# A change to a kernel

A Trainium2 kernel in raw Bass. Each change is traced through the code before it is run; then its result is given, and at the end why.

## The inputs

From the reference program:

~~~python
kernel_name = 'mk_cond_resid_d2_seqx_r2_8d22db'
~~~

The reference program's inputs, by name, type and shape:

~~~text
x: float32 [64, 128, 2048]
cond_128: float32 [64, 128]
fside_S_0: float32 [128]
L0_cond_weight: float32 [128, 32, 9]
L0_cond_c_weight: float32 [128, 128]
L1_cond_W0: float32 [128, 128]
L1_cond_b0: float32 [128]
L1_cond_W1: float32 [128, 128]
L1_cond_b1: float32 [128]
L1_cond_W2: float32 [128, 8]
L1_cond_b2: float32 [8]
L1_cond_weight: float32 [8, 128, 128, 1]
L1_cond_bias_k: float32 [8, 128]
~~~

## The kernel

This version passes the check below.

~~~python
from contextlib import ExitStack
import concourse.bass as bass
from concourse import mybir
F32 = mybir.dt.float32
F32R = mybir.dt.float32r
ALU = mybir.AluOpType
ACT = mybir.ActivationFunctionType
AX = mybir.AxisListType
P = 128
PH = 4
U = 4
Q = 32
DMA = 16
AHEAD = 4
LAG = 2
MIX_LATE = 2
OFFSETS = (0, 1, 4, 5, 8, 9, 2, 3, 6, 7, 10, 11)
def after(sample, lag):
    n, k = sample
    return n + (k + lag) // U, (k + lag) % U
def number(sample):
    n, k = sample
    return n * U + k
def done(sample, each=1, lag=0):
    n, k = sample
    return n * (U * each) + (k + 1 + lag) * each
def buf(sample):
    return sample[1] % 2
def uses(sample):
    n, k = sample
    return n * (U // 2) + k // 2
def at_least(eng, sem, value):
    if isinstance(value, int) and value <= 0:
        return
    eng.wait_ge(sem, value)
def cond_resid_kernel(nc, x, cond, bias, conv_w, ctx_w, w0, b0, w1, b1, w2, b2, mix_w, mix_b, out):
    NS, C, T = x.shape
    CG, K = conv_w.shape[1:]
    G = C // CG
    NK = mix_b.shape[0]
    N = T // PH
    M = K + PH - 1
    ROUNDS = NS // U
    PC = NK + 1
    CONV, MIX = 3 * M, 3 * G
    STEPS = CONV + MIX
    assert C == P and CG == Q and G == PH and N == 512 and K == 2 * PH + 1 and NS % U == 0
    assert NK * NS == 512 and LAG * (G - 1) < MIX + 1
    with ExitStack() as stack:
        def sb(name, shape, dt=F32):
            return stack.enter_context(nc.sbuf_tensor(name, shape, dt))
        def sem(name):
            return stack.enter_context(nc.semaphore(name))
        def two(make, name, *args):
            return [make(f"{name}{k}", *args) for k in range(2)]
        x_in = two(sb, "x_in", [P, T])
        x_ph = two(sb, "x_ph", [P, PH, N])
        x_hi = two(sb, "x_hi", [P, PH, N + 2], F32R)
        x_lo = two(sb, "x_lo", [P, PH, N + 2], F32R)
        def x_inner(tile):
            return tile[:, :, 1:N + 1]
        def x_halo(tile):
            return tile[:, :, 0:N + 2:N + 1]
        def x_at(tile, rows, m):
            return tile[rows, m % PH, m // PH:m // PH + N]
        y_hi = [sb(f"y_hi{k}", [P, G, N], F32R) for k in range(U)]
        y_lo = [sb(f"y_lo{k}", [P, G, N], F32R) for k in range(U)]
        z_out = two(sb, "z_out", [P, T])
        par = [sb(f"par{k}", [P, PC]) for k in range(U)]
        mix_prod = sb("mix_prod", [P, NK, P])
        mix_sum_f = sb("mix_sum_f", [P, P])
        mix_f = sb("mix_f", [P, P])
        mix_parts = two(sb, "mix_parts", [P, 2, P], F32R)
        mix_rep = two(sb, "mix_rep", [P, G, 2, P], F32R)
        mix_dram = [nc.dram_tensor(f"mix_dram{k}", [P, 2, P], F32, kind="Internal").ap() for k in range(2)]
        cw_hi = sb("cw_hi", [P, M, P], F32R)
        cw_lo = sb("cw_lo", [P, M, P], F32R)
        cw_nat = sb("cw_nat", [P, CG, K])
        wt_hi = sb("wt_hi", [P, K, Q], F32R)
        wt_lo = sb("wt_lo", [P, K, Q], F32R)
        ctxw_nat = sb("ctxw_nat", [P, P])
        cond_nat = sb("cond_nat", [NS, P])
        cond_t = sb("cond_t", [P, NS])
        ctxw_t = sb("ctxw_t", [P, P])
        w0_sb = sb("w0_sb", [P, P])
        w1_sb = sb("w1_sb", [P, P])
        w2_sb = sb("w2_sb", [P, NK])
        b2_sb = sb("b2_sb", [1, NK])
        cols = sb("cols", [P, 3])
        mixb_sb = sb("mixb_sb", [NK, P])
        mixw_nat = z_out[0][:, 0:NK * P].rearrange("o (k i) -> o k i", k=NK)
        mixw_t = sb("mixw_t", [P, NK, P])
        h1 = sb("h1", [P, NS])
        h2 = sb("h2", [P, NS])
        ident = sb("ident", [P, P])
        ones = sb("ones", [NS, P])
        spare = sb("spare", [1, 2])
        top = sb("top", [NS, 1])
        ntop = sb("ntop", [NS, 1])
        expd = sb("expd", [NS, NK])
        total = sb("total", [NS, 1])
        inv = sb("inv", [NS, 1])
        att = sb("att", [NS, NK])
        mixb_t = sb("mixb_t", [P, NK])
        aggb_prod = z_out[1][:, 0:NS * NK].rearrange("p (s k) -> p s k", k=NK)
        att_diag = z_out[1][0:NS, 1024:1024 + NS * NK].rearrange("p (s k) -> p s k", k=NK)
        ctx_c = sb("ctx_c", [P, NS])
        agg_b = sb("agg_b", [P, NS])
        table = sb("table", [P, NS, PC])
        ps = stack.enter_context(nc.psum_tensor("ps", [P, 8, 512], F32))
        y_ps = ps[:, 0:G, :]
        z_ps = ps[:, G:G + PH, :]
        wt_ps = ps[:, 0, 0:K * Q].rearrange("p (k o) -> p k o", k=K)
        cond_loaded = sem("cond_loaded")
        mlp_loaded = sem("mlp_loaded")
        mixw_loaded = sem("mixw_loaded")
        conv_w_loaded = sem("conv_w_loaded")
        ident_made = sem("ident_made")
        consts_made = sem("consts_made")
        cw_cleared = sem("cw_cleared")
        halos_cleared = sem("halos_cleared")
        taps_turned = sem("taps_turned")
        wt_split = sem("wt_split")
        cw_hi_placed = sem("cw_hi_placed")
        cw_lo_placed = sem("cw_lo_placed")
        cond_turned = sem("cond_turned")
        cond_copied = sem("cond_copied")
        mixw_turned = sem("mixw_turned")
        mixw_copied = sem("mixw_copied")
        mlp_mm = sem("mlp_mm")
        mlp_act = sem("mlp_act")
        soft = sem("soft")
        ctx_mm = sem("ctx_mm")
        ctx_made = sem("ctx_made")
        ctx_mix_mm = sem("ctx_mix_mm")
        att_mm = sem("att_mm")
        table_made = sem("table_made")
        x_loaded = two(sem, "x_loaded")
        x_split_ph = sem("x_split_ph")
        x_first_split = sem("x_first_split")
        x_first_half = sem("x_first_half")
        x_hi_made = sem("x_hi_made")
        x_lo_made = sem("x_lo_made")
        y_ready = sem("y_ready")
        y_hi_made = sem("y_hi_made")
        y_lo_made = sem("y_lo_made")
        par_made = sem("par_made")
        par_first = sem("par_first")
        prod_made = sem("prod_made")
        mix_sum = sem("mix_sum")
        mix_hi_made = sem("mix_hi_made")
        mix_made = sem("mix_made")
        mix_stored = two(sem, "mix_stored")
        mix_loaded = two(sem, "mix_loaded")
        z_ready = sem("z_ready")
        z_read = sem("z_read")
        z_last_read = two(sem, "z_last_read")
        z_stored = two(sem, "z_stored")
        def exists(sample):
            n, _ = sample
            return not isinstance(n, int) or 0 <= n < ROUNDS
        def is_sample(s, b):
            return isinstance(s[0], int) and number(s) == b
        def pipeline(eng, slot):
            last = ROUNDS - 1
            for s in range(2 * U):
                slot((s // U, s % U))
            with eng.Fori(2, last) as n:
                for k in range(U):
                    slot((n, k))
            for s in range(U * last, NS + 3):
                slot((s // U, s % U))
        def y_at(s):
            return z_ps if is_sample(s, 1) else y_ps
        def z_at(s):
            return y_ps if is_sample(s, NS - 2) else z_ps
        block = stack.enter_context(nc.Block())
        @block.sync
        def _(sp):
            def ahead(*values):
                for v in values:
                    if not isinstance(v, int):
                        sp.compute_val(v)
                return values
            def load(s):
                if not exists(s):
                    return
                b, taken = ahead(number(s), done(s, lag=-2))
                at_least(sp, x_split_ph, taken)
                sp.dma_start(x_in[buf(s)][:, :], x[b, :, :]).then_inc(x_loaded[buf(s)], DMA)
            def store_mix(s):
                if not exists(s):
                    return
                b = buf(s)
                made, taken = ahead(done(s), DMA * G * uses(s))
                sp.wait_ge(mix_made, made)
                at_least(sp, mix_loaded[b], taken)
                sp.dma_start(mix_dram[b][:, :, :], mix_parts[b][:, :, :].bitcast(F32)).then_inc(mix_stored[b], DMA)
            def load_mix(s):
                if not exists(s):
                    return
                b = buf(s)
                stored, mixed = ahead(DMA * (uses(s) + 1), done(s, PH, lag=-2))
                sp.wait_ge(mix_stored[b], stored)
                at_least(sp, z_ready, mixed)
                for r in range(PH):
                    sp.dma_start(mix_rep[b][Q * r:Q * r + Q, :, :, :].bitcast(F32).rearrange("c g h o -> c g (h o)"),
                                 mix_dram[b].rearrange("(g c) h o -> c g (h o)", g=G)).then_inc(mix_loaded[b], DMA)
            def store(s):
                if not exists(s) or is_sample(s, NS - 1):
                    return
                b, read = ahead(number(s), done(s, 2))
                sp.wait_ge(z_read, read)
                sp.dma_start(out[b, :, :], z_out[buf(s)][:, :]).then_inc(z_stored[buf(s)], DMA)
            sp.dma_start(cw_nat[:, :, :], conv_w[:, :, :]).then_inc(conv_w_loaded, DMA)
            load((0, 0))
            sp.dma_start(mixw_nat[:, :, :], mix_w.rearrange("k o i a -> o k (i a)")).then_inc(mixw_loaded, DMA)
            load((0, 1))
            load((0, 2))
            load((0, 3))
            def slot(s):
                load_mix(after(s, -1))
                store(after(s, -3))
                load(after(s, AHEAD))
                store_mix(s)
            pipeline(sp, slot)
            for h in range(2):
                sp.wait_ge(z_last_read[h], 2)
                sp.dma_start(out[NS - 1, :, h * (T // 2):(h + 1) * (T // 2)],
                             z_out[(NS - 1) % 2][:, h * (T // 2):(h + 1) * (T // 2)]).then_inc(z_stored[(NS - 1) % 2], DMA)
            sp.wait_ge(z_stored[0], DMA * (NS // 2))
            sp.wait_ge(z_stored[1], DMA * (NS // 2 + 1))
        @block.tensor
        def _(pe):
            pe.wait_ge(ident_made, 2)
            pe.wait_ge(conv_w_loaded, DMA)
            for k in range(K):
                for g in range(G):
                    rows = slice(Q * g, Q * g + Q)
                    mm = pe.matmul(wt_ps[rows, k, :], cw_nat[rows, :, k], ident[rows, rows],
                                   start=True, stop=k != K // 2)
                if k == K // 2:
                    for g in range(G):
                        rows = slice(Q * g, Q * g + Q)
                        mm = pe.matmul(wt_ps[rows, k, :], ident[rows, rows], ident[rows, rows],
                                       start=False, stop=True)
            mm.then_inc(taps_turned, 1)
            def keep_warm(times):
                for _ in range(times):
                    pe.matmul(ps[:, 3, 0:P], ident[:, :], ident[:, :], start=True, stop=True)
            def third_layer():
                pe.wait_ge(mlp_act, 2)
                pe.wait_ge(consts_made, 1)
                pe.matmul(ps[0:NS, 5, 0:NK], h2[:, :], w2_sb[:, :], start=True, stop=False)
                pe.matmul(ps[0:NS, 5, 0:NK], ones[0:1, 0:NS], b2_sb[:, :], start=False, stop=True).then_inc(mlp_mm, 1)
            def attention():
                pe.wait_ge(soft, 6)
                pe.wait_ge(mixw_copied, 1)
                pe.matmul(ps[:, 7, :], ones[:, :], att_diag.rearrange("p s k -> p (s k)"),
                          start=True, stop=True).then_inc(att_mm, 1)
            def context():
                pe.wait_ge(cond_copied, 3)
                pe.matmul(ps[:, 4, 0:NS], ctxw_t[:, :], cond_t[:, :], start=True, stop=True).then_inc(ctx_mm, 1)
            def context_mixed():
                pe.wait_ge(ctx_made, 1)
                for k in range(NK):
                    mm = pe.matmul(ps[:, 6, k * NS:(k + 1) * NS], mixw_t[:, k, :], ctx_c[:, :], start=True, stop=True)
                mm.then_inc(ctx_mix_mm, 1)
            between = {4: third_layer, 20: context, 23: attention, 29: context_mixed}
            def conv_step(s, g, i):
                if not exists(s):
                    return
                rows = slice(Q * g, Q * g + Q)
                if i == 0:
                    if g == 0:
                        if is_sample(s, 0):
                            pe.wait_ge(x_first_half, 1)
                        else:
                            pe.wait_ge(x_hi_made, done(s))
                    if is_sample(s, 1):
                        if g == 0:
                            pe.wait_ge(table_made, 2)
                    elif is_sample(s, 2):
                        pe.wait_ge(y_lo_made, g + 1)
                    elif not is_sample(s, 0):
                        pe.wait_ge(y_lo_made, done(s, G, lag=-2) + g + 1)
                if g == 0 and i == M and is_sample(s, 0):
                    pe.wait_ge(x_hi_made, 1)
                if g == 0 and i == 2 * M:
                    pe.wait_ge(x_lo_made, done(s))
                if i < 2 * M:
                    m, w, xx = OFFSETS[i // 2], (cw_hi, cw_lo)[i % 2], x_hi
                else:
                    m, w, xx = OFFSETS[i - 2 * M], cw_hi, x_lo
                mm = pe.matmul(y_at(s)[:, g, :], w[rows, m, :], x_at(xx[buf(s)], rows, m),
                               start=i == 0, stop=i == CONV - 1)
                if i == CONV - 1:
                    mm.then_inc(y_ready, 1)
            def mix_step(s, r, i):
                if not exists(s):
                    return
                rows = slice(Q * r, Q * r + Q)
                if i == 0:
                    if r == 0:
                        pe.wait_ge(mix_loaded[buf(s)], DMA * G * (uses(s) + 1))
                    if is_sample(s, 0):
                        pe.wait_ge(y_lo_made, G + r + 1)
                    elif is_sample(s, NS - 2):
                        pe.wait_ge(y_lo_made, G * (NS - 1) + r + 1)
                    elif is_sample(s, NS - 1):
                        if r % 2 == 0:
                            pe.wait_ge(z_read, 2 * (NS - 3) + r // 2 + 1)
                        if r == 0:
                            pe.wait_ge(y_lo_made, G * NS)
                    elif r % 2 == 0:
                        pe.wait_ge(z_read, done(s, 2, lag=-2) + r // 2 + 1)
                if i < 2 * G:
                    g, h, yy = i // 2, i % 2, y_hi
                else:
                    g, h, yy = i - 2 * G, 0, y_lo
                mm = pe.matmul(z_at(s)[:, r, :], mix_rep[buf(s)][rows, g, h, :], yy[s[1]][rows, g, :],
                               start=i == 0, stop=i == MIX - 1)
                if i == MIX - 1:
                    mm.then_inc(z_ready, 1)
            def steps(s):
                if isinstance(s[0], int) and number(s) < MIX_LATE:
                    return CONV
                if isinstance(s[0], int) and number(s) >= NS:
                    return MIX
                return CONV + MIX
            def step(s, t, i):
                if steps(s) == MIX:
                    mix_step(after(s, -MIX_LATE), t, i)
                elif i < CONV:
                    conv_step(s, t, i)
                else:
                    mix_step(after(s, -MIX_LATE), t, i - CONV)
            def slot(s):
                for i in range(steps(s)):
                    if is_sample(s, 0) and i in between:
                        between[i]()
                    for t in range(PH):
                        if i >= LAG * t:
                            step(s, t, i - LAG * t)
                        elif not is_sample(s, 0):
                            step(after(s, -1), t, i - LAG * t + steps(after(s, -1)))
            keep_warm(2)
            pe.wait_ge(cond_loaded, DMA * 3)
            pe.transpose(ps[:, 4, 0:NS], cond_nat[:, :], ident[0:NS, 0:NS])
            pe.transpose(ps[:, 4, 3 * P:3 * P + NK], mixb_sb[:, :], ident[0:NK, 0:NK])
            pe.transpose(ps[:, 4, P:2 * P], ctxw_nat[:, :], ident[:, :]).then_inc(cond_turned, 1)
            pe.wait_ge(mixw_loaded, DMA)
            for k in range(NK // 2):
                pe.transpose(ps[:, 6, k * P:k * P + P], mixw_nat[:, k, :], ident[:, :])
            pe.wait_ge(mlp_loaded, DMA * 7)
            pe.wait_ge(cond_copied, 1)
            pe.matmul(ps[:, 5, 0:NS], w0_sb[:, :], cond_t[:, :], start=True, stop=True).then_inc(mlp_mm, 1)
            for k in range(NK // 2, NK):
                mm = pe.transpose(ps[:, 7, (k - NK // 2) * P:(k - NK // 2) * P + P], mixw_nat[:, k, :], ident[:, :])
            mm.then_inc(mixw_turned, 1)
            pe.wait_ge(mlp_act, 1)
            pe.matmul(ps[:, 5, 0:NS], w1_sb[:, :], h1[:, :], start=True, stop=True).then_inc(mlp_mm, 1)
            keep_warm(4)
            pe.wait_ge(cw_hi_placed, PH)
            pe.wait_ge(cw_lo_placed, PH)
            pe.wait_ge(halos_cleared, 4)
            pipeline(pe, slot)
        @block.scalar
        def _(act):
            def split_phases(s):
                if not exists(s):
                    return
                act.wait_ge(x_loaded[buf(s)], DMA * (uses(s) + 1))
                at_least(act, x_lo_made, done(s, lag=-2))
                nc.scalar.activation(x_ph[buf(s)][:, :, :], x_in[buf(s)][:, :].rearrange("c (n q) -> c q n", q=PH),
                                     ACT.Copy).then_inc(x_split_ph, 1)
            def split_half(h):
                pair = slice(2 * h, 2 * h + 2)
                return nc.scalar.activation(x_ph[0][:, pair, :],
                                            x_in[0][:, :].rearrange("c (n q) -> c q n", q=PH)[:, pair, :], ACT.Copy)
            def round_y(s, g):
                if not exists(s):
                    return
                act.wait_ge(y_ready, done(s, G, lag=-1) + g + 1)
                if g == 0:
                    at_least(act, z_ready, done(s, PH, lag=-U))
                nc.scalar.activation(y_hi[s[1]][:, g, :], y_at(s)[:, g, :], ACT.Copy).then_inc(y_hi_made, 1)
            def take_z(s, h):
                if not exists(s) or is_sample(s, NS - 1):
                    return
                act.wait_ge(z_ready, done(s, PH, lag=-1) + 2 * h + 2)
                if h == 0:
                    act.wait_ge(par_made, done(s))
                    at_least(act, z_stored[buf(s)], DMA * uses(s))
                pair = slice(2 * h, 2 * h + 2)
                nc.scalar.activation(z_out[buf(s)][:, :].rearrange("c (n q) -> c n q", q=PH)[:, :, pair],
                                     z_at(s)[:, pair, :].rearrange("c q n -> c n q"),
                                     ACT.Identity, bias=par[s[1]][:, NK:NK + 1]).then_inc(z_read, 1)
            for to, of, loaded in (
                (cond_nat[:, :], cond[:, :], cond_loaded),
                (ctxw_nat[:, :], ctx_w[:, :], cond_loaded),
                (mixb_sb[:, :], mix_b[:, :], cond_loaded),
                (w0_sb[:, :], w0[:, :], mlp_loaded),
                (cols[:, 1:2], b0.rearrange("(c a) -> c a", a=1), mlp_loaded),
                (w1_sb[:, :], w1[:, :], mlp_loaded),
                (cols[:, 2:3], b1.rearrange("(c a) -> c a", a=1), mlp_loaded),
                (w2_sb[:, :], w2[:, :], mlp_loaded),
                (b2_sb[:, :], b2.rearrange("(a k) -> a k", a=1), mlp_loaded),
                (cols[:, 0:1], bias.rearrange("(c a) -> c a", a=1), mlp_loaded),
            ):
                act.dma_start(to, of).then_inc(loaded, DMA)
            act.wait_ge(consts_made, 1)
            nc.scalar.activation(spare[0:1, 0:1], ones[0:1, 0:1], ACT.Gelu)
            act.wait_ge(x_loaded[0], DMA)
            split_half(0).then_inc(x_first_split, 1)
            act.wait_ge(mlp_loaded, DMA * 7)
            act.wait_ge(mlp_mm, 1)
            nc.scalar.activation(h1[:, :], ps[:, 5, 0:NS], ACT.Gelu, bias=cols[:, 1:2]).then_inc(mlp_act, 1)
            split_half(1).then_inc(x_split_ph, 1)
            act.wait_ge(mlp_mm, 2)
            nc.scalar.activation(h2[:, :], ps[:, 5, 0:NS], ACT.Gelu, bias=cols[:, 2:3]).then_inc(mlp_act, 1)
            nc.scalar.activation(spare[0:1, 1:2], ones[0:1, 0:1], ACT.Exp)
            act.wait_ge(soft, 2)
            nc.scalar.activation(expd[:, :], ps[0:NS, 5, 0:NK], ACT.Exp, bias=ntop[:, 0:1]).then_inc(mlp_act, 1)
            split_phases((0, 1))
            def slot(s):
                take_z(after(s, -3), 0)
                take_z(after(s, -3), 1)
                split_phases(after(s, 2))
                for g in range(G):
                    round_y(s, g)
            pipeline(act, slot)
            act.wait_ge(par_made, NS)
            act.wait_ge(z_stored[(NS - 1) % 2], DMA * (NS // 2 - 1))
            act.wait_ge(z_ready, PH * (NS - 1) + 2)
            for h in range(2):
                n = slice(h * (N // 2), (h + 1) * (N // 2))
                nc.scalar.activation(z_out[(NS - 1) % 2][:, :].rearrange("c (n q) -> c n q", q=PH)[:, n, 0:2],
                                     z_ps[:, 0:2, n].rearrange("c q n -> c n q"),
                                     ACT.Identity, bias=par[U - 1][:, NK:NK + 1]).then_inc(z_last_read[h], 1)
        @block.vector
        def _(dve):
            def round_x(s):
                if not exists(s):
                    return
                dve.wait_ge(x_split_ph, done(s))
                at_least(dve, y_ready, done(s, G, lag=-2))
                nc.vector.tensor_copy(x_inner(x_hi[buf(s)]), x_ph[buf(s)][:, :, :]).then_inc(x_hi_made, 1)
            def rest_x(s):
                if not exists(s):
                    return
                dve.wait_ge(x_hi_made, done(s))
                nc.vector.tensor_tensor(x_inner(x_lo[buf(s)]), x_ph[buf(s)][:, :, :],
                                        x_inner(x_hi[buf(s)]).bitcast(F32), ALU.subtract).then_inc(x_lo_made, 1)
            def rest_y(s, g):
                if not exists(s):
                    return
                dve.wait_ge(y_hi_made, done(s, G, lag=-1) + g + 1)
                if g == 0:
                    at_least(dve, z_ready, done(s, PH, lag=-U))
                nc.vector.tensor_tensor(y_lo[s[1]][:, g, :], y_at(s)[:, g, :], y_hi[s[1]][:, g, :].bitcast(F32),
                                        ALU.subtract).then_inc(y_lo_made, 1)
            dve.wait_ge(taps_turned, 1)
            nc.vector.tensor_copy(wt_hi[:, :, :], wt_ps).then_inc(wt_split, 1)
            dve.wait_ge(wt_split, 1)
            nc.vector.tensor_tensor(wt_lo[:, :, :], wt_ps, wt_hi[:, :, :].bitcast(F32),
                                    ALU.subtract).then_inc(wt_split, 1)
            dve.wait_ge(cond_turned, 1)
            nc.vector.tensor_copy(cond_t[:, :], ps[:, 4, 0:NS]).then_inc(cond_copied, 1)
            dve.wait_ge(wt_split, 2)
            dve.wait_ge(cw_cleared, 2)
            for r in range(PH):
                nc.vector.tensor_copy(cw_lo[:, r:r + K, Q * r:Q * r + Q], wt_lo[:, :, :].bitcast(F32)
                                      ).then_inc(cw_lo_placed, 1)
            dve.wait_ge(x_first_split, 1)
            nc.vector.tensor_copy(x_inner(x_hi[0])[:, 0:2, :], x_ph[0][:, 0:2, :]).then_inc(x_first_half, 1)
            dve.wait_ge(x_split_ph, 1)
            nc.vector.tensor_copy(x_inner(x_hi[0])[:, 2:4, :], x_ph[0][:, 2:4, :]).then_inc(x_hi_made, 1)
            dve.wait_ge(mlp_mm, 3)
            nc.vector.tensor_reduce(top[:, :], ps[0:NS, 5, 0:NK], AX.X, ALU.max).then_inc(soft, 1)
            dve.wait_ge(soft, 1)
            nc.vector.tensor_scalar(ntop[:, :], top[:, :], -1.0, None, ALU.mult).then_inc(soft, 1)
            dve.wait_ge(x_first_half, 1)
            rest_x((0, 0))
            dve.wait_ge(mlp_act, 3)
            nc.vector.tensor_reduce(total[:, :], expd[:, :], AX.X, ALU.add).then_inc(soft, 1)
            dve.wait_ge(soft, 3)
            nc.vector.reciprocal(inv[:, :], total[:, :]).then_inc(soft, 1)
            dve.wait_ge(soft, 4)
            nc.vector.tensor_scalar(att[:, :], expd[:, :], inv[:, 0:1], None, ALU.mult).then_inc(soft, 1)
            nc.vector.tensor_copy(ctxw_t[:, :], ps[:, 4, P:2 * P]).then_inc(cond_copied, 1)
            nc.vector.tensor_copy(mixb_t[:, :], ps[:, 4, 3 * P:3 * P + NK]).then_inc(cond_copied, 1)
            dve.wait_ge(mixw_turned, 1)
            nc.vector.tensor_copy(mixw_t[:, :, :].rearrange("i k o -> i (k o)"),
                                  ps[:, 6:8, :].rearrange("i b n -> i (b n)")).then_inc(mixw_copied, 1)
            dve.wait_ge(soft, 5)
            nc.vector.tensor_tensor(att_diag, ident[0:NS, 0:NS].unsqueeze(2).broadcast_to([NS, NS, NK]),
                                    att[:, :].unsqueeze(1).broadcast_to([NS, NS, NK]), ALU.mult).then_inc(soft, 1)
            dve.wait_ge(ctx_mm, 1)
            nc.vector.tensor_scalar(ctx_c[:, :], ps[:, 4, 0:NS], cols[:, 0:1], None, ALU.add).then_inc(ctx_made, 1)
            dve.wait_ge(att_mm, 1)
            nc.vector.tensor_copy(table[:, :, 0:NK], ps[:, 7, :].rearrange("p (s k) -> p s k", k=NK)
                                  ).then_inc(table_made, 1)
            dve.wait_ge(ctx_mix_mm, 1)
            nc.vector.tensor_tensor(aggb_prod, ps[:, 6, :].rearrange("p (k s) -> p s k", k=NK),
                                    mixb_t[:, :].unsqueeze(1).broadcast_to([P, NS, NK]),
                                    ALU.add).then_inc(table_made, 1)
            round_x((0, 1))
            rest_x((0, 1))
            def finish_table():
                dve.wait_ge(table_made, 2)
                nc.vector.tensor_tensor(aggb_prod, aggb_prod, table[:, :, 0:NK], ALU.mult).then_inc(table_made, 1)
                dve.wait_ge(table_made, 3)
                nc.vector.tensor_reduce(agg_b[:, :], aggb_prod, AX.X, ALU.add).then_inc(table_made, 1)
                dve.wait_ge(table_made, 4)
                nc.vector.tensor_tensor(table[:, :, NK:NK + 1].rearrange("p s a -> p (s a)"), agg_b[:, :],
                                        ctx_c[:, :], ALU.add).then_inc(table_made, 1)
            def slot(s):
                if not is_sample(s, 0):
                    round_x(after(s, 1))
                    rest_x(after(s, 1))
                for g in range(G):
                    rest_y(s, g)
                if is_sample(s, 0):
                    finish_table()
            pipeline(dve, slot)
            dve.wait_ge(par_made, NS)
            dve.wait_ge(z_stored[(NS - 1) % 2], DMA * (NS // 2 - 1))
            dve.wait_ge(z_ready, PH * NS)
            for h in range(2):
                n = slice(h * (N // 2), (h + 1) * (N // 2))
                nc.vector.tensor_scalar(z_out[(NS - 1) % 2][:, :].rearrange("c (n q) -> c n q", q=PH)[:, n, 2:4],
                                        z_ps[:, 2:4, n].rearrange("c q n -> c n q"),
                                        par[U - 1][:, NK:NK + 1], None, ALU.add).then_inc(z_last_read[h], 1)
        @block.gpsimd
        def _(pool):
            nc.gpsimd.memset(ident[:, :], 0.0).then_inc(ident_made, 1)
            pool.wait_ge(ident_made, 1)
            nc.gpsimd.affine_select(out=ident[:, :], in_=ident[:, :], compare_op=ALU.not_equal, fill=1.0,
                                    base=0, pattern=[[-1, P]], channel_multiplier=1).then_inc(ident_made, 1)
            nc.gpsimd.memset(ones[:, :], 1.0).then_inc(consts_made, 1)
            for part in (cw_hi, cw_lo):
                nc.gpsimd.memset(part[:, :, :].bitcast(F32), 0.0).then_inc(cw_cleared, 1)
            for part in (x_hi, x_lo):
                for k in range(2):
                    nc.gpsimd.memset(x_halo(part[k]).bitcast(F32), 0.0).then_inc(halos_cleared, 1)
            pool.wait_ge(wt_split, 1)
            pool.wait_ge(cw_cleared, 1)
            for r in range(PH):
                nc.gpsimd.tensor_copy(cw_hi[:, r:r + K, Q * r:Q * r + Q], wt_hi[:, :, :].bitcast(F32)
                                      ).then_inc(cw_hi_placed, 1)
            def mix_matrix(s):
                if not exists(s):
                    return
                at_least(pool, z_read, done(s, 2, lag=-U))
                if is_sample(s, 0):
                    nc.gpsimd.tensor_copy(par[0][:, 0:NK], table[:, 0, 0:NK]).then_inc(par_first, 1)
                    pool.wait_ge(par_first, 1)
                else:
                    nc.gpsimd.tensor_copy(par[s[1]][:, :], table[:, number(s), :]).then_inc(par_made, 1)
                    pool.wait_ge(par_made, done(s))
                for k in range(0, NK, NK // 2):
                    ks = slice(k, k + NK // 2)
                    nc.gpsimd.tensor_tensor(mix_prod[:, ks, :], mixw_t[:, ks, :],
                                            par[s[1]][:, ks].unsqueeze(2).broadcast_to([P, NK // 2, P]),
                                            ALU.mult).then_inc(prod_made, 1)
                pool.wait_ge(prod_made, done(s, 2))
                for n, half in enumerate((4, 2)):
                    nc.gpsimd.tensor_tensor(mix_prod[:, 0:half, :], mix_prod[:, 0:half, :],
                                            mix_prod[:, half:2 * half, :], ALU.add).then_inc(mix_sum, 1)
                    pool.wait_ge(mix_sum, done(s, 3, lag=-1) + n + 1)
                nc.gpsimd.tensor_tensor(mix_sum_f[:, :], mix_prod[:, 0, :], mix_prod[:, 1, :],
                                        ALU.add).then_inc(mix_sum, 1)
                pool.wait_ge(mix_sum, done(s, 3))
                nc.gpsimd.tensor_tensor(mix_f[:, :], mix_sum_f[:, :], ident[:, :], ALU.add)
                at_least(pool, mix_stored[buf(s)], DMA * uses(s))
                nc.gpsimd.tensor_tensor(mix_parts[buf(s)][:, 0, :], mix_sum_f[:, :], ident[:, :],
                                        ALU.add).then_inc(mix_hi_made, 1)
                pool.wait_ge(mix_hi_made, done(s))
                nc.gpsimd.tensor_tensor(mix_parts[buf(s)][:, 1, :], mix_f[:, :],
                                        mix_parts[buf(s)][:, 0, :].bitcast(F32),
                                        ALU.subtract).then_inc(mix_made, 1)
                pool.wait_ge(mix_made, done(s))
                if is_sample(s, 0):
                    pool.wait_ge(table_made, 5)
                    nc.gpsimd.tensor_copy(par[0][:, NK:PC], table[:, 0, NK:PC]).then_inc(par_made, 1)
            pool.wait_ge(table_made, 1)
            pool.wait_ge(mixw_copied, 1)
            pipeline(pool, mix_matrix)
_INS = ["x", "cond_128", "fside_S_0", "L0_cond_weight", "L0_cond_c_weight", "L1_cond_W0", "L1_cond_b0",
        "L1_cond_W1", "L1_cond_b1", "L1_cond_W2", "L1_cond_b2", "L1_cond_weight", "L1_cond_bias_k"]
def kernel(**inputs):
    import numpy as np
    import concourse.bacc as bacc
    from concourse.bass_utils import run_bass_kernel_spmd
    nc = bacc.Bacc("TRN2", target_bir_lowering=False, num_devices=1)
    arrays, args = {}, []
    for name in _INS:
        a = np.ascontiguousarray(inputs[name])
        arrays[f"in_{name}_dram"] = a
        args.append(nc.dram_tensor(f"in_{name}_dram", a.shape, mybir.dt.from_np(a.dtype), kind="ExternalInput").ap())
    shape = inputs["x"].shape
    args.append(nc.dram_tensor("out_dram", shape, F32, kind="ExternalOutput").ap())
    cond_resid_kernel(nc, *args)
    r = run_bass_kernel_spmd(nc, [arrays], core_ids=[0])
    return r.results[0]["out_dram"]
~~~

## The check

Each version is built for the chip and then run in the instruction-level simulator with its race detector on. The run must end, and the outputs must be finite and agree with the reference within bounds. A version can fail by a data race, a semaphore race, a deadlock, NaN or inf, wrong values, a read of memory that it has not written, or a refusal by the build. The simulator fills memory that was never written with NaN and refuses most reads of bytes that still belong to an earlier tile.

## Change 1, to the kernel above

~~~diff
--- before.py
+++ after.py
@@ -14,7 +14,7 @@
 AHEAD = 4
 LAG = 2
 MIX_LATE = 2
-OFFSETS = (0, 1, 4, 5, 8, 9, 2, 3, 6, 7, 10, 11)
+OFFSETS = (0, 4, 8, 1, 5, 9, 2, 6, 10, 3, 7, 11)
 def after(sample, lag):
     n, k = sample
     return n + (k + lag) // U, (k + lag) % U
@@ -71,7 +71,7 @@
         mix_sum_f = sb("mix_sum_f", [P, P])
         mix_f = sb("mix_f", [P, P])
         mix_parts = two(sb, "mix_parts", [P, 2, P], F32R)
-        mix_rep = two(sb, "mix_rep", [P, G, 2, P], F32R)
+        mix_rep = [sb(f"mix_rep{k}", [P, G, 2, P], F32R) for k in range(3)]
         mix_dram = [nc.dram_tensor(f"mix_dram{k}", [P, 2, P], F32, kind="Internal").ap() for k in range(2)]
         cw_hi = sb("cw_hi", [P, M, P], F32R)
         cw_lo = sb("cw_lo", [P, M, P], F32R)
@@ -112,6 +112,7 @@
         z_ps = ps[:, G:G + PH, :]
         wt_ps = ps[:, 0, 0:K * Q].rearrange("p (k o) -> p k o", k=K)
         cond_loaded = sem("cond_loaded")
+        later_loaded = sem("later_loaded")
         mlp_loaded = sem("mlp_loaded")
         mixw_loaded = sem("mixw_loaded")
         conv_w_loaded = sem("conv_w_loaded")
@@ -137,8 +138,7 @@
         table_made = sem("table_made")
         x_loaded = two(sem, "x_loaded")
         x_split_ph = sem("x_split_ph")
-        x_first_split = sem("x_first_split")
-        x_first_half = sem("x_first_half")
+        x_first_phase = sem("x_first_phase")
         x_hi_made = sem("x_hi_made")
         x_lo_made = sem("x_lo_made")
         y_ready = sem("y_ready")
@@ -174,6 +174,8 @@
             return z_ps if is_sample(s, 1) else y_ps
         def z_at(s):
             return y_ps if is_sample(s, NS - 2) else z_ps
+        def rep_at(s):
+            return mix_rep[2 if is_sample(s, NS - 1) else buf(s)]
         block = stack.enter_context(nc.Block())
         @block.sync
         def _(sp):
@@ -185,7 +187,9 @@
             def load(s):
                 if not exists(s):
                     return
-                b, taken = ahead(number(s), done(s, lag=-2))
+                b, taken = ahead(number(s), done(s, lag=-3))
+                if is_sample(s, 2):
+                    sp.wait_ge(x_lo_made, 1)
                 at_least(sp, x_split_ph, taken)
                 sp.dma_start(x_in[buf(s)][:, :], x[b, :, :]).then_inc(x_loaded[buf(s)], DMA)
             def store_mix(s):
@@ -202,9 +206,10 @@
                 b = buf(s)
                 stored, mixed = ahead(DMA * (uses(s) + 1), done(s, PH, lag=-2))
                 sp.wait_ge(mix_stored[b], stored)
-                at_least(sp, z_ready, mixed)
+                if not is_sample(s, NS - 1):
+                    at_least(sp, z_ready, mixed)
                 for r in range(PH):
-                    sp.dma_start(mix_rep[b][Q * r:Q * r + Q, :, :, :].bitcast(F32).rearrange("c g h o -> c g (h o)"),
+                    sp.dma_start(rep_at(s)[Q * r:Q * r + Q, :, :, :].bitcast(F32).rearrange("c g h o -> c g (h o)"),
                                  mix_dram[b].rearrange("(g c) h o -> c g (h o)", g=G)).then_inc(mix_loaded[b], DMA)
             def store(s):
                 if not exists(s) or is_sample(s, NS - 1):
@@ -215,6 +220,7 @@
             sp.dma_start(cw_nat[:, :, :], conv_w[:, :, :]).then_inc(conv_w_loaded, DMA)
             load((0, 0))
             sp.dma_start(mixw_nat[:, :, :], mix_w.rearrange("k o i a -> o k (i a)")).then_inc(mixw_loaded, DMA)
+            sp.wait_ge(mlp_loaded, DMA * 6)
             load((0, 1))
             load((0, 2))
             load((0, 3))
@@ -248,6 +254,14 @@
             def keep_warm(times):
                 for _ in range(times):
                     pe.matmul(ps[:, 3, 0:P], ident[:, :], ident[:, :], start=True, stop=True)
+            def second_layer():
+                pe.wait_ge(mlp_act, 1)
+                pe.matmul(ps[:, 5, 0:NS], w1_sb[:, :], h1[:, :], start=True, stop=True).then_inc(mlp_mm, 1)
+            def turn_mixw():
+                pe.wait_ge(mixw_loaded, DMA)
+                for k in range(NK):
+                    mm = pe.transpose(ps[:, 6 + k // 4, k % 4 * P:k % 4 * P + P], mixw_nat[:, k, :], ident[:, :])
+                mm.then_inc(mixw_turned, 1)
             def third_layer():
                 pe.wait_ge(mlp_act, 2)
                 pe.wait_ge(consts_made, 1)
@@ -259,14 +273,16 @@
                 pe.matmul(ps[:, 7, :], ones[:, :], att_diag.rearrange("p s k -> p (s k)"),
                           start=True, stop=True).then_inc(att_mm, 1)
             def context():
-                pe.wait_ge(cond_copied, 3)
+                pe.wait_ge(cond_copied, 2)
                 pe.matmul(ps[:, 4, 0:NS], ctxw_t[:, :], cond_t[:, :], start=True, stop=True).then_inc(ctx_mm, 1)
             def context_mixed():
                 pe.wait_ge(ctx_made, 1)
+                pe.wait_ge(later_loaded, DMA * 2)
+                pe.transpose(ps[:, 4, 3 * P:3 * P + NK], mixb_sb[:, :], ident[0:NK, 0:NK])
                 for k in range(NK):
                     mm = pe.matmul(ps[:, 6, k * NS:(k + 1) * NS], mixw_t[:, k, :], ctx_c[:, :], start=True, stop=True)
                 mm.then_inc(ctx_mix_mm, 1)
-            between = {4: third_layer, 20: context, 23: attention, 29: context_mixed}
+            between = {5: second_layer, 7: context, 10: third_layer, 12: turn_mixw, 23: attention, 26: context_mixed}
             def conv_step(s, g, i):
                 if not exists(s):
                     return
@@ -274,7 +290,7 @@
                 if i == 0:
                     if g == 0:
                         if is_sample(s, 0):
-                            pe.wait_ge(x_first_half, 1)
+                            pe.wait_ge(x_first_phase, 1)
                         else:
                             pe.wait_ge(x_hi_made, done(s))
                     if is_sample(s, 1):
@@ -284,7 +300,9 @@
                         pe.wait_ge(y_lo_made, g + 1)
                     elif not is_sample(s, 0):
                         pe.wait_ge(y_lo_made, done(s, G, lag=-2) + g + 1)
-                if g == 0 and i == M and is_sample(s, 0):
+                if g == 0 and i in (6, 12) and is_sample(s, 0):
+                    pe.wait_ge(x_first_phase, i // 6 + 1)
+                if g == 0 and i == 18 and is_sample(s, 0):
                     pe.wait_ge(x_hi_made, 1)
                 if g == 0 and i == 2 * M:
                     pe.wait_ge(x_lo_made, done(s))
@@ -318,7 +336,7 @@
                     g, h, yy = i // 2, i % 2, y_hi
                 else:
                     g, h, yy = i - 2 * G, 0, y_lo
-                mm = pe.matmul(z_at(s)[:, r, :], mix_rep[buf(s)][rows, g, h, :], yy[s[1]][rows, g, :],
+                mm = pe.matmul(z_at(s)[:, r, :], rep_at(s)[rows, g, h, :], yy[s[1]][rows, g, :],
                                start=i == 0, stop=i == MIX - 1)
                 if i == MIX - 1:
                     mm.then_inc(z_ready, 1)
@@ -344,23 +362,14 @@
                             step(s, t, i - LAG * t)
                         elif not is_sample(s, 0):
                             step(after(s, -1), t, i - LAG * t + steps(after(s, -1)))
-            keep_warm(2)
-            pe.wait_ge(cond_loaded, DMA * 3)
-            pe.transpose(ps[:, 4, 0:NS], cond_nat[:, :], ident[0:NS, 0:NS])
-            pe.transpose(ps[:, 4, 3 * P:3 * P + NK], mixb_sb[:, :], ident[0:NK, 0:NK])
-            pe.transpose(ps[:, 4, P:2 * P], ctxw_nat[:, :], ident[:, :]).then_inc(cond_turned, 1)
-            pe.wait_ge(mixw_loaded, DMA)
-            for k in range(NK // 2):
-                pe.transpose(ps[:, 6, k * P:k * P + P], mixw_nat[:, k, :], ident[:, :])
-            pe.wait_ge(mlp_loaded, DMA * 7)
+            keep_warm(5)
+            pe.wait_ge(cond_loaded, DMA * 2)
+            pe.transpose(ps[:, 4, 0:NS], cond_nat[:, :], ident[0:NS, 0:NS]).then_inc(cond_turned, 1)
+            pe.transpose(ps[:, 7, 0:P], ctxw_nat[:, :], ident[:, :]).then_inc(cond_turned, 1)
+            pe.wait_ge(mlp_loaded, DMA * 6)
             pe.wait_ge(cond_copied, 1)
             pe.matmul(ps[:, 5, 0:NS], w0_sb[:, :], cond_t[:, :], start=True, stop=True).then_inc(mlp_mm, 1)
-            for k in range(NK // 2, NK):
-                mm = pe.transpose(ps[:, 7, (k - NK // 2) * P:(k - NK // 2) * P + P], mixw_nat[:, k, :], ident[:, :])
-            mm.then_inc(mixw_turned, 1)
-            pe.wait_ge(mlp_act, 1)
-            pe.matmul(ps[:, 5, 0:NS], w1_sb[:, :], h1[:, :], start=True, stop=True).then_inc(mlp_mm, 1)
-            keep_warm(4)
+            keep_warm(1)
             pe.wait_ge(cw_hi_placed, PH)
             pe.wait_ge(cw_lo_placed, PH)
             pe.wait_ge(halos_cleared, 4)
@@ -374,10 +383,9 @@
                 at_least(act, x_lo_made, done(s, lag=-2))
                 nc.scalar.activation(x_ph[buf(s)][:, :, :], x_in[buf(s)][:, :].rearrange("c (n q) -> c q n", q=PH),
                                      ACT.Copy).then_inc(x_split_ph, 1)
-            def split_half(h):
-                pair = slice(2 * h, 2 * h + 2)
-                return nc.scalar.activation(x_ph[0][:, pair, :],
-                                            x_in[0][:, :].rearrange("c (n q) -> c q n", q=PH)[:, pair, :], ACT.Copy)
+            def round_phase(q):
+                return nc.scalar.activation(x_inner(x_hi[0])[:, q, :],
+                                            x_in[0][:, :].rearrange("c (n q) -> c q n", q=PH)[:, q, :], ACT.Copy)
             def round_y(s, g):
                 if not exists(s):
                     return
@@ -399,26 +407,28 @@
             for to, of, loaded in (
                 (cond_nat[:, :], cond[:, :], cond_loaded),
                 (ctxw_nat[:, :], ctx_w[:, :], cond_loaded),
-                (mixb_sb[:, :], mix_b[:, :], cond_loaded),
                 (w0_sb[:, :], w0[:, :], mlp_loaded),
                 (cols[:, 1:2], b0.rearrange("(c a) -> c a", a=1), mlp_loaded),
                 (w1_sb[:, :], w1[:, :], mlp_loaded),
                 (cols[:, 2:3], b1.rearrange("(c a) -> c a", a=1), mlp_loaded),
                 (w2_sb[:, :], w2[:, :], mlp_loaded),
                 (b2_sb[:, :], b2.rearrange("(a k) -> a k", a=1), mlp_loaded),
-                (cols[:, 0:1], bias.rearrange("(c a) -> c a", a=1), mlp_loaded),
+                (mixb_sb[:, :], mix_b[:, :], later_loaded),
+                (cols[:, 0:1], bias.rearrange("(c a) -> c a", a=1), later_loaded),
             ):
                 act.dma_start(to, of).then_inc(loaded, DMA)
             act.wait_ge(consts_made, 1)
             nc.scalar.activation(spare[0:1, 0:1], ones[0:1, 0:1], ACT.Gelu)
             act.wait_ge(x_loaded[0], DMA)
-            split_half(0).then_inc(x_first_split, 1)
-            act.wait_ge(mlp_loaded, DMA * 7)
+            round_phase(0).then_inc(x_first_phase, 1)
+            round_phase(1).then_inc(x_first_phase, 1)
+            act.wait_ge(mlp_loaded, DMA * 6)
             act.wait_ge(mlp_mm, 1)
             nc.scalar.activation(h1[:, :], ps[:, 5, 0:NS], ACT.Gelu, bias=cols[:, 1:2]).then_inc(mlp_act, 1)
-            split_half(1).then_inc(x_split_ph, 1)
+            round_phase(2).then_inc(x_first_phase, 1)
             act.wait_ge(mlp_mm, 2)
             nc.scalar.activation(h2[:, :], ps[:, 5, 0:NS], ACT.Gelu, bias=cols[:, 2:3]).then_inc(mlp_act, 1)
+            round_phase(3).then_inc(x_hi_made, 1)
             nc.scalar.activation(spare[0:1, 1:2], ones[0:1, 0:1], ACT.Exp)
             act.wait_ge(soft, 2)
             nc.scalar.activation(expd[:, :], ps[0:NS, 5, 0:NK], ACT.Exp, bias=ntop[:, 0:1]).then_inc(mlp_act, 1)
@@ -443,7 +453,7 @@
             def round_x(s):
                 if not exists(s):
                     return
-                dve.wait_ge(x_split_ph, done(s))
+                dve.wait_ge(x_split_ph, done(s, lag=-1))
                 at_least(dve, y_ready, done(s, G, lag=-2))
                 nc.vector.tensor_copy(x_inner(x_hi[buf(s)]), x_ph[buf(s)][:, :, :]).then_inc(x_hi_made, 1)
             def rest_x(s):
@@ -465,47 +475,53 @@
             dve.wait_ge(wt_split, 1)
             nc.vector.tensor_tensor(wt_lo[:, :, :], wt_ps, wt_hi[:, :, :].bitcast(F32),
                                     ALU.subtract).then_inc(wt_split, 1)
-            dve.wait_ge(cond_turned, 1)
-            nc.vector.tensor_copy(cond_t[:, :], ps[:, 4, 0:NS]).then_inc(cond_copied, 1)
             dve.wait_ge(wt_split, 2)
             dve.wait_ge(cw_cleared, 2)
             for r in range(PH):
                 nc.vector.tensor_copy(cw_lo[:, r:r + K, Q * r:Q * r + Q], wt_lo[:, :, :].bitcast(F32)
                                       ).then_inc(cw_lo_placed, 1)
-            dve.wait_ge(x_first_split, 1)
-            nc.vector.tensor_copy(x_inner(x_hi[0])[:, 0:2, :], x_ph[0][:, 0:2, :]).then_inc(x_first_half, 1)
-            dve.wait_ge(x_split_ph, 1)
-            nc.vector.tensor_copy(x_inner(x_hi[0])[:, 2:4, :], x_ph[0][:, 2:4, :]).then_inc(x_hi_made, 1)
+            dve.wait_ge(cond_turned, 1)
+            nc.vector.tensor_copy(cond_t[:, :], ps[:, 4, 0:NS]).then_inc(cond_copied, 1)
+            dve.wait_ge(cond_turned, 2)
+            nc.vector.tensor_copy(ctxw_t[:, :], ps[:, 7, 0:P]).then_inc(cond_copied, 1)
+            def rest_half(h):
+                pair = slice(2 * h, 2 * h + 2)
+                return nc.vector.tensor_tensor(x_inner(x_lo[0])[:, pair, :],
+                                               x_in[0][:, :].rearrange("c (n q) -> c q n", q=PH)[:, pair, :],
+                                               x_inner(x_hi[0])[:, pair, :].bitcast(F32), ALU.subtract)
+            dve.wait_ge(x_first_phase, 2)
+            rest_half(0)
             dve.wait_ge(mlp_mm, 3)
             nc.vector.tensor_reduce(top[:, :], ps[0:NS, 5, 0:NK], AX.X, ALU.max).then_inc(soft, 1)
             dve.wait_ge(soft, 1)
             nc.vector.tensor_scalar(ntop[:, :], top[:, :], -1.0, None, ALU.mult).then_inc(soft, 1)
-            dve.wait_ge(x_first_half, 1)
-            rest_x((0, 0))
+            dve.wait_ge(x_hi_made, 1)
+            rest_half(1).then_inc(x_lo_made, 1)
             dve.wait_ge(mlp_act, 3)
             nc.vector.tensor_reduce(total[:, :], expd[:, :], AX.X, ALU.add).then_inc(soft, 1)
             dve.wait_ge(soft, 3)
             nc.vector.reciprocal(inv[:, :], total[:, :]).then_inc(soft, 1)
             dve.wait_ge(soft, 4)
             nc.vector.tensor_scalar(att[:, :], expd[:, :], inv[:, 0:1], None, ALU.mult).then_inc(soft, 1)
-            nc.vector.tensor_copy(ctxw_t[:, :], ps[:, 4, P:2 * P]).then_inc(cond_copied, 1)
-            nc.vector.tensor_copy(mixb_t[:, :], ps[:, 4, 3 * P:3 * P + NK]).then_inc(cond_copied, 1)
+            dve.wait_ge(soft, 5)
+            nc.vector.tensor_tensor(att_diag, ident[0:NS, 0:NS].unsqueeze(2).broadcast_to([NS, NS, NK]),
+                                    att[:, :].unsqueeze(1).broadcast_to([NS, NS, NK]), ALU.mult).then_inc(soft, 1)
             dve.wait_ge(mixw_turned, 1)
             nc.vector.tensor_copy(mixw_t[:, :, :].rearrange("i k o -> i (k o)"),
                                   ps[:, 6:8, :].rearrange("i b n -> i (b n)")).then_inc(mixw_copied, 1)
-            dve.wait_ge(soft, 5)
-            nc.vector.tensor_tensor(att_diag, ident[0:NS, 0:NS].unsqueeze(2).broadcast_to([NS, NS, NK]),
-                                    att[:, :].unsqueeze(1).broadcast_to([NS, NS, NK]), ALU.mult).then_inc(soft, 1)
+            dve.wait_ge(later_loaded, DMA * 2)
             dve.wait_ge(ctx_mm, 1)
             nc.vector.tensor_scalar(ctx_c[:, :], ps[:, 4, 0:NS], cols[:, 0:1], None, ALU.add).then_inc(ctx_made, 1)
             dve.wait_ge(att_mm, 1)
             nc.vector.tensor_copy(table[:, :, 0:NK], ps[:, 7, :].rearrange("p (s k) -> p s k", k=NK)
                                   ).then_inc(table_made, 1)
+            round_x((0, 1))
             dve.wait_ge(ctx_mix_mm, 1)
+            nc.vector.tensor_copy(mixb_t[:, :], ps[:, 4, 3 * P:3 * P + NK]).then_inc(cond_copied, 1)
+            dve.wait_ge(cond_copied, 3)
             nc.vector.tensor_tensor(aggb_prod, ps[:, 6, :].rearrange("p (k s) -> p s k", k=NK),
                                     mixb_t[:, :].unsqueeze(1).broadcast_to([P, NS, NK]),
                                     ALU.add).then_inc(table_made, 1)
-            round_x((0, 1))
             rest_x((0, 1))
             def finish_table():
                 dve.wait_ge(table_made, 2)
~~~

### Trace

1. Hunks in order.
- `OFFSETS` is regrouped by phase `m % 4`.
- `mix_rep` gets a third buffer; `rep_at` gives it to sample 63.
- Semaphores: `later_loaded` and `x_first_phase` are added, `x_first_split` and `x_first_half` removed.
- `load` waits `lag=-3`, plus `x_lo_made >= 1` for sample 2. `load_mix` drops `z_ready` for sample 63. SP waits `mlp_loaded >= 96` before `load((0, 1))`.
- PE: `second_layer` and `turn_mixw` move into `between`; `context` waits `cond_copied >= 2`; the `mixb` transpose moves to `context_mixed`; sample 0 waits per phase; `ctxw` turns into bank 7.
- ACT: `round_phase` writes `x_hi[0]` from `x_in[0]`; two DMAs move to `later_loaded`.
- DVE: `round_x` waits `lag=-1`; `rest_half` is new; the prologue is reordered.

Sizes: `mixw_nat` and `mix_prod` halves (4, 2) give NK = 8, NS = 64, T = 2048, M = 12, CONV = 36, MIX = 12.

2. Space. Per partition: `x_in` 16384, `x_ph` 16384, `x_hi` and `x_lo` 32896, `y_hi` and `y_lo` 65536, `z_out` 16384, `mix_rep` 12288, `cw_hi` and `cw_lo` 12288, `mix_prod` and `mixw_t` 8192, the rest about 15000. The total is near 191 KiB, well under 208 KiB. Semaphores go down by one.

3. `x_split_ph` no longer counts sample 0, so it reads s after the split of sample s. `round_x(s)` waits `done(s, lag=-1)` = s, which matches. `load(s)` waits s − 2, the split of the last reader of that buffer: sample 3 waits 1, sample 63 waits 61. For sample 2 the value is 0; is `x_in[0]` free? `x_lo_made >= 1` comes from `rest_half(1)`, issued after `x_hi_made >= 1` from `round_phase(3)`. `rest_half(0)` carries no increment and is covered only through DVE queue order, which the Trainium skill (PSUM — Partial Sum Buffer) gives as strict FIFO.

4. DMA counts. `cond_loaded` has two DMAs (32), `mlp_loaded` six (96), `later_loaded` two (32); each wait asks for the full count. `cols[:, 0:1]` is read by `ctx_c` after `later_loaded >= 32`, `mixb_sb` by PE after the same wait.

5. Phase waits for sample 0. Step i uses `OFFSETS[i // 2]`: i = 0–5 phase 0 (wait 1), 6–11 phase 1 (wait 2), 12–17 phase 2 (wait 3), 18–23 phase 3 (`x_hi_made >= 1`), and i = 24 waits `x_lo_made >= 1`. Groups 1–3 lag behind group 0, so its waits cover them. All twelve offsets appear, so the sum is unchanged.

6. Does the prologue close a cycle? PE i=5 needs `mlp_act` 1, which needs `mlp_mm` 1 from the prologue. i=7 needs `cond_copied` 2. i=10 needs `h2`, which needs `mlp_mm` 2 from i=5. i=18 needs `round_phase(3)`, directly after `h2`. i=23 needs `soft` 6 and `mixw_copied`, both reachable after i=10 and i=12. i=26 needs `ctx_made`, which needs only i=7 and DMAs. DVE `round_x((0, 1))` needs `split_phases((0, 1))`, which follows `expd` and `load((0, 1))`; none depends on later PE work. No cycle.

7. Can different increments meet `x_hi_made`? ACT gives 1 with `round_phase(3)`; DVE gives 2 in `round_x((0, 1))`, after its own `dve.wait_ge(x_hi_made, 1)`. The order is fixed.

8. PSUM banks 4–7 in the prologue.
- Bank 4: `context` writes after `cond_copied >= 2`; the `mixb` transpose follows `ctx_made`; DVE reads it after `ctx_mix_mm`, set by a later PE matmul.
- Bank 7: the `ctxw_t` copy is increment 2 of `cond_copied`, awaited at i=7 before `turn_mixw` at i=12. `attention` waits `mixw_copied`.
- Bank 6: `context_mixed` follows that same wait.
- Sample 1 writes banks 4–7 after `table_made >= 2`; that increment follows `cond_copied >= 3`, so the `mixb_t` read of bank 4 has ended.
- Bank 0: conv waits `cw_lo_placed`, after `wt_split` 2. `keep_warm` uses bank 3 on PE alone.

9. `x_hi[0]` inner is written by ACT while the halo is written by GpSimd; columns 0 and 513 against 1–512, disjoint. The new operand is an `F32R` output of `activation`; `round_y` has that form from PSUM, and on the build's handling of it from SBUF the Trainium skill does not say.

10. Sample 63 in `load_mix`. `mix_rep[2]` has no earlier reader, so the dropped `z_ready` wait is not needed for the bytes. What else did it order? The four DMAs still do `.then_inc(mix_loaded[b], DMA)` with b = 1, and PE waits on that semaphore in `mix_step`: `pe.wait_ge(mix_loaded[buf(s)], DMA * G * (uses(s) + 1))`.
- Sample 61: `uses` = 30, PE waits for 64·31 = 1984, issued in slot 63 at i = 36.
- Sample 63: `uses` = 31, its increments carry the count from 1984 to 2048.
- Before the change SP waited `z_ready >= done(63, 4, lag=-2)` = 248, the end of sample 61's mix, which lies after PE's wait for 1984.

11. Does another wait put the new increments after PE's wait? SP issues `load_mix(63)` in slot 64. Its earlier waits: `z_ready >= 244` in `load_mix(62)`, `z_read >= 122` in `store(60)`, `mix_made >= 64`, `mix_loaded[1] >= 1984`, `mix_stored[1] >= 512`. `z_ready` 244 is the last matmul of sample 60's mix, r = 3, issued in slot 63 at i = 5, before i = 36. `mix_made` 64 rests on `z_read >= 120`, older still. `store(61)` comes after `load_mix(63)` in the slot. Nothing ties the increments to PE's wait.

12. Is data at risk? `store_mix(63)` has SP itself wait `at_least(sp, mix_loaded[b], taken)` with taken = 64·31 = 1984, so all of sample 61's DMAs land before those of 63 are issued, and PE never reads stale `mix_rep[1]`. The hazard that the Trainium skill (DMA: Bandwidth & Descriptors) describes, later completions filling an earlier count, is closed for the bytes. The increments above 1984 remain unordered with PE's wait for 1984, which can be met at 1984 or at any later value. A rough timing: the store and load round trip starts near slot 63 i = 5, and about 120 matmuls separate that from i = 36, so the increments likely arrive before PE reaches its wait.

13. PE reads `rep_at(63)` after `mix_loaded[1] >= 2048`, and `mix_dram[1]` has no later writer. Closed.

14. Weighing. The prologue checks close on waits or queue order, with slight doubt on `rest_half(0)`. The one open finding is the set of `mix_loaded[1]` increments of sample 63, no longer ordered after PE's wait for 1984. It cannot corrupt data, and a detector that accepts SP's own wait for 1984 as fixing which increments meet the value would let the run pass. The forecast is a semaphore race, with a pass as the close alternative.

Verdict before the run: it fails with a semaphore race (chance of passing: 42 in 100).

### Result

The version passed the check. It also gave the right result on a Trainium2 chip.

## Why change 1 passed

A near version failed with a data race:

~~~text
PsumBankConflict: PSUM bank conflict (core 0): DVE READ(ps) and the earlier PE WRITE(ps) both use PSUM bank 4, partitions 0-31, and nothing orders them: the earlier instruction is PE instruction #47 and engine DVE is only synchronized with PE instructions through #46.
Prior Instruction I-426 :  PE Matmult out=[dt.float32@ps_set+2176:[[4096, 128], [1, 128]]] in=[dt.float32@ident_set:[[128, 128], [1, 128]], dt.float32@ctxw_nat_set:[[128, 128], [1, 128]]] start_tensor_calc=True stop_tensor_calc=True is_transpose=True tile_size=(128, 128) tile_position=(0, 0)  update:S[cond_turned]++1
[cut]
~~~

From that version to this one:

~~~diff
--- before.py
+++ after.py
@@ -366,5 +366,5 @@
             pe.wait_ge(cond_loaded, DMA * 2)
             pe.transpose(ps[:, 4, 0:NS], cond_nat[:, :], ident[0:NS, 0:NS]).then_inc(cond_turned, 1)
-            pe.transpose(ps[:, 4, P:2 * P], ctxw_nat[:, :], ident[:, :]).then_inc(cond_turned, 1)
+            pe.transpose(ps[:, 7, 0:P], ctxw_nat[:, :], ident[:, :]).then_inc(cond_turned, 1)
             pe.wait_ge(mlp_loaded, DMA * 6)
             pe.wait_ge(cond_copied, 1)
@@ -484,5 +484,5 @@
             nc.vector.tensor_copy(cond_t[:, :], ps[:, 4, 0:NS]).then_inc(cond_copied, 1)
             dve.wait_ge(cond_turned, 2)
-            nc.vector.tensor_copy(ctxw_t[:, :], ps[:, 4, P:2 * P]).then_inc(cond_copied, 1)
+            nc.vector.tensor_copy(ctxw_t[:, :], ps[:, 7, 0:P]).then_inc(cond_copied, 1)
             def rest_half(h):
                 pair = slice(2 * h, 2 * h + 2)
~~~

The closest risk is the pair of prologue transposes. The change gives each its own `cond_turned` increment, so DVE copies `ps[:, 4, 0:NS]` after `dve.wait_ge(cond_turned, 1)` while PE may still be turning `ctxw_nat`. `pe.transpose(ps[:, 7, 0:P], ctxw_nat[:, :], ident[:, :])` keeps that write out of bank 4, and its reader waits `cond_turned >= 2`.

The near version wrote `ps[:, 4, P:2 * P]`. The message names I-426, the `ctxw_nat` transpose at offset 2176 = 4·512 + 128. It is PE #47, after 40 tap matmuls, `keep_warm(5)` and the `cond_nat` transpose as #46. DVE was synchronized only through #46, so the reader is the `cond_t` copy, the only DVE read of bank 4 ahead of `dve.wait_ge(cond_turned, 2)`.

The rule comes from the Trainium skill (PSUM — Partial Sum Buffer), and the message agrees: two engines in one bank and quadrant collide even on disjoint columns. The near version on a chip: not run. The original kernel also turned `ctxw_nat` into bank 4, protected by a single `cond_turned` increment on the last transpose.

The dropped `z_ready` wait for sample 63 is covered in the code. `at_least(sp, mix_loaded[b], taken)` in `store_mix` waits for 1984 before sample 63's loads are issued, so PE's wait for 1984 cannot pass without all of sample 61's loads.

The trace in hindsight. Step 12 found the closing line, then set it aside: "The increments above 1984 remain unordered with PE's wait for 1984". It assumed that later increments must follow every waiter. `at_least(sp, mix_loaded[b], taken)` puts them after all 1984 earlier ones, so the increments that meet PE's wait are fixed. The passing version keeps this pattern, and it is no fault. Step 14 ranked it above a pass anyway.

Step 8 never visited the `cond_t` copy against the `ctxw_nat` transpose. Step 1 only noted "`ctxw` turns into bank 7". The split `cond_turned` increments showed why the bank mattered.

Step 2's "Semaphores go down by one" is false: two are added and two removed. Step 6's "needs only i=7 and DMAs" is incomplete: in DVE program order `ctx_c` also follows `mlp_mm >= 3` and `mixw_turned`, from i=10 and i=12. Both precede i=26, so no cycle forms.

To carry over. When one increment after several PE writes is split so that a reader starts early, check that the remaining writes go to a different PSUM bank or quadrant than the one being read. When a wait before a DMA is dropped, check whether the issuing engine still waits for the semaphore's full earlier count before calling it a semaphore race.
